# A change to a kernel

A Trainium2 kernel in Tile for eight cores. Each change is traced through the code before it is run; then its result is given, and at the end why.

## The inputs

From the reference program:

~~~python
kernel_name = 'mk_adaln_d1_jaxref_r8_065c93'
~~~

The reference program's inputs, by name, type and shape, before any split over the cores:

~~~text
L0_attn_hidden_states: bfloat16 [4, 1024, 128]
L0_attn_q_a: bfloat16 [16, 128, 64]
L0_attn_q_b: bfloat16 [16, 64, 8]
L0_attn_k_a: bfloat16 [16, 128, 64]
L0_attn_k_b: bfloat16 [16, 64, 8]
L0_attn_v_w: bfloat16 [128, 128]
L0_attn_v_b: bfloat16 [128]
L0_attn_o_w: bfloat16 [128, 128]
L0_attn_o_b: bfloat16 [128]
L0_ffn_gate_w: bfloat16 [128, 8]
L0_ffn_bias: bfloat16 [8]
L0_ffn_up_w: bfloat16 [8, 128, 512]
L0_ffn_up_b: bfloat16 [8, 512]
L0_ffn_down_w: bfloat16 [8, 512, 128]
L0_ffn_down_b: bfloat16 [8, 128]
L0_ffn_sw_up: bfloat16 [128, 512]
L0_ffn_sb_up: bfloat16 [512]
L0_ffn_sw_down: bfloat16 [512, 128]
L0_ffn_sb_down: bfloat16 [128]
L0_c: bfloat16 [4, 128]
L0_wmod: bfloat16 [128, 768]
~~~

## The kernel

This version passes the check below.

~~~python
import numpy as np
import concourse.bass as bass
import concourse.tile as tile
from concourse import mybir
BF = mybir.dt.bfloat16
F32 = mybir.dt.float32
I32 = mybir.dt.int32
AF = mybir.ActivationFunctionType
OP = mybir.AluOpType
AX = mybir.AxisListType
ET = mybir.EngineType
P = 128
NS = 4
H = 16
NE = 8
SCALE = float(1.0 / np.sqrt(8.0))
def input_shard_spec():
    return {
        "L0_attn_hidden_states": (("core_a", "core_b"), None, None),
        "L0_c": (("core_a", "core_b"), None),
    }
def bank_kinds(hf):
    full = []
    if hf == 1:
        for s in range(4):
            for jp in range(2):
                full.append([(s, 2 * jp, 2, 0, 256, 0, False)])
    b = 4 * hf
    own = []
    for jp in range(2):
        own.append([(b, 2 * jp, 2, 0, 256, 0, True)])
    for jp in range(2):
        own.append([(b + 1, 2 * jp, 2, 64, 192, 0, True), (b + 3, 2 * jp, 2, 192, 64, 384, True)])
    own.append([(b + 2, 0, 4, 128, 128, 0, True)])
    kinds = full[:4] + own + full[4:]
    return kinds
def kernel(tc, ins, outs):
    nc = tc.nc
    I = {k[3:]: v for k, v in ins.items()}
    out = outs[0]
    pid = nc.partition_id()
    par = nc.snap(pid % 2, min_val=0, max_val=1)
    mask_np = np.zeros((2, P, 64), np.float32)
    for c in range(2):
        for j in range(64):
            mask_np[c, : 4 * (j // 2) + 2 * c + j % 2 + 1, j] = 1.0
    mask_d = nc.inline_tensor(mask_np, name="maskc")
    with (
        tc.tile_pool(name="const", bufs=1) as cp,
        tc.tile_pool(name="work", bufs=3) as wp,
        tc.tile_pool(name="pt", bufs=8) as ptp,
        tc.tile_pool(name="small", bufs=4) as sp,
        tc.tile_pool(name="ps", bufs=1, space=bass.MemoryType.PSUM) as ps,
    ):
        def bank(b, shape=(P, 512), dt=F32, nb=1):
            return ps.tile(list(shape), dt, name=f"b{b}", offset=2048 * b, bufs=1, tag=f"b{b}_{nb}")
        mcount = [0]
        def tM(shape=(P, 512), dt=F32):
            mcount[0] += 1
            return bank((7, 4)[mcount[0] % 2], shape, dt)
        ms = tc.manual_schedule(engines={ET.PE, ET.DVE, ET.Activation, ET.Pool})
        ms.__enter__()
        ident = cp.tile([P, P], BF, name="ident")
        nc.gpsimd.memset(ident[:], 0.0)
        nc.gpsimd.affine_select(out=ident[:], in_=ident[:], compare_op=OP.not_equal, fill=1.0, base=0, pattern=[[-1, P]], channel_multiplier=1)
        mhalf = cp.tile([P, 4], F32, name="mhalf")
        nc.gpsimd.memset(mhalf[:], -0.5)
        x_sb = cp.tile([P, 2, 4, P], BF, name="x_sb")
        xv = I["attn_hidden_states"][0].rearrange("(f p i) d -> f p i d", f=2, i=4)
        nc.sync.dma_start(out=x_sb[:, 0], in_=xv[0])
        c_col = cp.tile([P, 1], BF, name="c_col")
        nc.scalar.dma_start(out=c_col[:], in_=I["c"].rearrange("o k -> k o"))
        ka = cp.tile([P, 8, P], BF, name="ka")
        nc.sync.dma_start(out=ka[:], in_=I["attn_k_a"].rearrange("h (a i t) r -> (h a) i (t r)", i=8, t=2))
        wmod = cp.tile([P, 768], BF, name="wmod")
        nc.scalar.dma_start(out=wmod[:], in_=I["wmod"][:, :])
        qa = cp.tile([P, 8, P], BF, name="qa")
        nc.sync.dma_start(out=qa[:], in_=I["attn_q_a"].rearrange("h (a i t) r -> (h a) i (t r)", i=8, t=2))
        qb = cp.tile([P, H, 8], BF, name="qb")
        kb = cp.tile([P, H, 8], BF, name="kb")
        for (t_, nm) in ((kb, "attn_k_b"), (qb, "attn_q_b")):
            for h2 in range(2):
                nc.gpsimd.dma_start(out=t_[64 * h2:64 * h2 + 64], in_=I[nm].rearrange("h r e -> r h e"))
        vaug = [cp.tile([P, 4, H, 32], BF, name=f"vaug{f}") for f in range(2)]
        vw = cp.tile([P, P], BF, name="vw")
        nc.sync.dma_start(out=vw[:], in_=I["attn_v_w"][:, :])
        nc.sync.dma_start(out=x_sb[:, 1], in_=xv[1])
        ow = cp.tile([P, P], BF, name="ow")
        nc.sync.dma_start(out=ow[:], in_=I["attn_o_w"][:, :])
        vb_col = cp.tile([P, 1], BF, name="vb_col")
        nc.sync.dma_start(out=vb_col[:], in_=I["attn_v_b"].rearrange("(k o) -> k o", o=1))
        ob_col = cp.tile([P, 1], BF, name="ob_col")
        nc.sync.dma_start(out=ob_col[:], in_=I["attn_o_b"].rearrange("(k o) -> k o", o=1))
        gate_w = cp.tile([P, NE], BF, name="gate_w")
        nc.sync.dma_start(out=gate_w[:], in_=I["ffn_gate_w"][:, :])
        gbias_row = cp.tile([1, NE], BF, name="gbias_row")
        nc.sync.dma_start(out=gbias_row[:], in_=I["ffn_bias"].rearrange("(o e) -> o e", o=1))
        upw = cp.tile([P, NE + 1, 512], BF, name="upw")
        dnw = cp.tile([P, NE + 1, 4, P], BF, name="dnw")
        nc.sync.dma_start(out=upw[:, NE], in_=I["ffn_sw_up"][:, :])
        nc.sync.dma_start(out=dnw[:, NE], in_=I["ffn_sw_down"].rearrange("(p c) d -> p c d", c=4))
        num_np = np.zeros((1, 2, NE, NE), np.float32)
        num_np[0, 0] = np.arange(NE)[None, :]
        num_np[0, 1] = np.arange(NE)[None, :] < np.arange(NE)[:, None]
        num_d = nc.inline_tensor(num_np, name="numc")
        num = cp.tile([1, 2, NE, NE], F32, name="num")
        nc.sync.dma_start(out=num[:], in_=num_d[:, :])
        upb = cp.tile([P, NE + 1, 4], BF, name="upb")
        nc.sync.dma_start(out=upb[:, 0:NE], in_=I["ffn_up_b"].rearrange("e (p c) -> p e c", c=4))
        nc.sync.dma_start(out=upb[:, NE], in_=I["ffn_sb_up"].rearrange("(p c) -> p c", c=4))
        dnb = cp.tile([NE + 1, P], BF, name="dnb")
        nc.sync.dma_start(out=dnb[0:NE], in_=I["ffn_down_b"][:, :])
        nc.sync.dma_start(out=dnb[NE:NE + 1], in_=I["ffn_sb_down"].rearrange("(o d) -> o d", o=1))
        for e in range(0, NE, 2):
            nc.sync.dma_start(out=upw[:, e:e + 2], in_=I["ffn_up_w"][e:e + 2].rearrange("e d i -> d e i"))
            nc.sync.dma_start(out=dnw[:, e:e + 2], in_=I["ffn_down_w"][e:e + 2].rearrange("e (p c) d -> p e c d", c=4))
        ones = cp.tile([P, P], BF, name="ones")
        nc.vector.memset(ones[:], 1.0)
        Wk = cp.tile([P, P], BF, name="Wk")
        Wq = cp.tile([P, 544], BF, name="Wq")
        nc.vector.memset(Wq[:], 0.0)
        def stats(src, n, between=()):
            between = list(between)
            mv = sp.tile([P, n, 2], F32, name="mv")
            sts = []
            for s in range(n):
                st = sp.tile([P, 6], F32, name="st")
                nc.vector.bn_stats(st[:], src[:, s])
                sts.append(st)
            if between:
                between.pop(0)()
            for s in range(n):
                nc.vector.bn_aggr(mv[:, s], sts[s][:])
                if between:
                    between.pop(0)()
            for f_ in between:
                f_()
            r = sp.tile([P, n], F32, name="rstd")
            nc.gpsimd.tensor_scalar(r[:], mv[:, :, 1], 1e-5, None, OP.add)
            nc.gpsimd.tensor_tensor(r[:], r[:], mhalf[:, 0:n], OP.pow)
            return mv, r
        def normalize(src, n, dst, mv, r):
            for s in range(n):
                nc.vector.tensor_scalar(dst[:, s], src[:, s], mv[:, s, 0:1], r[:, s:s + 1], OP.subtract, OP.mult)
        silu = sp.tile([P, 1], F32, name="silu")
        nc.scalar.activation(silu[:], c_col[:], AF.Tanh, scale=0.5)
        silu3 = cp.tile([P, 3], BF, name="silu3")
        def split_silu(k):
            nc.vector.tensor_copy(silu3[:, k:k + 1], silu[:])
        def rest_silu(k):
            nc.vector.tensor_tensor(silu[:], silu[:], silu3[:, k:k + 1], OP.subtract)
        silu_steps = [
            lambda: nc.vector.tensor_scalar(silu[:], silu[:], 0.5, 0.5, OP.mult, OP.add),
            lambda: nc.vector.tensor_tensor(silu[:], silu[:], c_col[:], OP.mult),
            lambda: split_silu(0), lambda: rest_silu(0), lambda: split_silu(1), lambda: rest_silu(1), lambda: split_silu(2),
        ]
        mod = cp.tile([P, 6], F32, name="mod")
        cap1 = cp.tile([P, 2], F32, name="cap1")
        hT = cp.tile([P, 1024], BF, name="hT")
        kT = [cp.tile([P, 512], BF, name=f"kT{f}") for f in range(2)]
        qT = [cp.tile([P, 4, 256], BF, name=f"qT{f}") for f in range(2)]
        vwT = cp.tile([P, P], BF, name="vwT")
        xh = [cp.tile([P, 4, P], BF, name=f"xh{f}") for f in range(2)]
        def to_hT(f, tp, eng):
            for s in range(4):
                for t in range(2):
                    nc.tensor.transpose(tp[64 * t:64 * t + 64, s], xh[f][:, s, t:128:2], ident[:])
            dst = hT[:, 512 * f:512 * f + 512].rearrange("d (p i) -> d i p", i=4)
            n = 4 // len(eng)
            for k, e_ in enumerate(eng):
                d_, t_ = dst[:, n * k:n * k + n], tp[:, n * k:n * k + n]
                if e_ == "act":
                    nc.scalar.activation(d_, t_, AF.Identity, bias=mod[:, 0:1], scale=cap1[:, 0:1])
                else:
                    nc.vector.tensor_scalar(d_, t_, cap1[:, 0:1], mod[:, 0:1], OP.mult, OP.add)
        def copy(eng, dst, src):
            if eng == "act":
                nc.scalar.copy(dst, src)
            else:
                nc.vector.tensor_copy(dst, src)
        def to_kT(f, pt, eng):
            nc.tensor.matmul(pt[:], Wk[:], hT[:, 512 * f:512 * f + 512], start=True, stop=True)
            copy(eng, kT[f][:], pt[:])
        def to_qT(f, jp, pt, eng):
            own = hT[:, 512 * f:512 * f + 512].rearrange("d (p c i) -> d c p i", c=2, i=2)
            for jj in range(2):
                nc.tensor.matmul(pt[:, 256 * jj:256 * jj + 256], Wq[:, 128 * (2 * jp + jj):128 * (2 * jp + jj) + 128], own[:, bass.ds(par, 1)].rearrange("d c p i -> d (c p) i"), start=True, stop=True)
            copy(eng, qT[f][:, 2 * jp:2 * jp + 2].rearrange("p j q -> p (j q)"), pt[:])
        def to_v(f, pt, eng):
            for s in range(4):
                nc.tensor.matmul(pt[:, 128 * s:128 * s + 128], hT[:, 512 * f + 128 * s:512 * f + 128 * s + 128], vwT[:], start=True, stop=True)
            copy(eng, vaug[f][:, :, :, 0:8], pt[:].rearrange("p (s h e) -> p s h e", s=4, h=H))
        def low_rank_T(a_, pt, eng):
            for i in range(8):
                nc.tensor.transpose(pt[:, i], a_[:, i], ident[:])
            aT = wp.tile([P, P, 8], BF, name="aT")
            n = 8 // len(eng)
            for k, e_ in enumerate(eng):
                copy(e_, aT[:, :, n * k:n * k + n].rearrange("r m i -> r i m"), pt[:, n * k:n * k + n])
            return aT
        def combine(aT, b_, pt):
            for h in range(H):
                for t in range(2):
                    nc.tensor.matmul(
                        pt[64 * t:64 * t + 64, 8 * h:8 * h + 8],
                        aT[64 * t:64 * t + 64, 8 * h:8 * h + 8].rearrange("r a i -> r (a i)"),
                        b_[64 * t:64 * t + 64, h], start=True, stop=True)
        mv, r = stats(x_sb[:, 0], 4, silu_steps)
        mask = cp.tile([P, 64], BF, name="mask")
        nc.gpsimd.dma_start(out=mask[:], in_=mask_d[bass.ds(par, 1)].rearrange("o p j -> p (o j)"))
        nc.gpsimd.memset(vaug[0][:], 1.0)
        aTk = low_rank_T(ka, bank(0, (P, 8, P), BF), ["act"])
        mod_ps = bank(5)
        for k in range(6):
            w = wmod[:, 128 * k:128 * k + 128]
            if k < 2:
                for t in range(2):
                    nc.tensor.matmul(mod_ps[64 * t:64 * t + 64, 3 * k:3 * k + 3], w[:, t:128:2], silu3[:], start=True, stop=True)
            else:
                nc.tensor.matmul(mod_ps[:, 3 * k:3 * k + 3], w, silu3[:], start=True, stop=True)
        nc.vector.tensor_reduce(mod[:], mod_ps[:, 0:18].rearrange("p (k t) -> p k t", t=3), AX.X, OP.add)
        nc.vector.tensor_scalar_add(cap1[:], mod[:, 1:5:3], 1.0)
        aTq = low_rank_T(qa, bank(1, (P, 8, P), BF), ["act"])
        normalize(x_sb[:, 0], 4, xh[0], mv, r)
        wk_ps = bank(2)
        combine(aTk, kb, wk_ps)
        nc.vector.tensor_copy(Wk[:], wk_ps[:, 0:P])
        to_hT(0, bank(6, (P, 4, P), BF), ["dve", "act"])
        wq_ps = bank(3)
        combine(aTq, qb, wq_ps)
        nc.vector.tensor_copy(
            Wq[:, 0:544].rearrange("d (j r) -> d j r", r=136)[:, :, 0:P].rearrange("d j (i jj e) -> d j i jj e", i=4, jj=4)[:, :, :, 0],
            wq_ps[:, 0:P].rearrange("d (i j e) -> d j i e", i=4, j=4))
        to_kT(0, bank(7), "act")
        to_qT(0, 0, bank(5), "dve")
        to_qT(0, 1, bank(6), "act")
        tvb = bank(4, (P, P), BF)
        for t in range(2):
            nc.tensor.transpose(tvb[64 * t:64 * t + 64], vw[:, t:128:2], ident[:])
        nc.vector.tensor_copy(vwT[:], tvb[:])
        mv1, r1 = stats(x_sb[:, 1], 4)
        nc.gpsimd.memset(vaug[1][:], 1.0)
        done_q = []
        def prep1():
            to_hT(1, tM((P, 4, P), BF), ["dve"])
            yield 2
            to_qT(1, 0, tM(), "dve")
            yield
            to_qT(1, 1, tM(), "dve")
            done_q.append(1)
            yield
        def prep1b():
            while not done_q:
                yield
            to_kT(1, tM(), "dve")
            yield
            to_v(1, tM(), "dve")
            yield
        gg = cp.tile([P, 2], F32, name="gg")
        owgT = cp.tile([P, P], BF, name="owgT")
        brow = cp.tile([1, 2, P], BF, name="brow")
        gb_bc = cp.tile([P, P], F32, name="gb_bc")
        rank = cp.tile([1, NE], F32, name="rank")
        def late_consts():
            while not done_q:
                yield -1
            sgn = sp.tile([P, 2], F32, name="sgn")
            m2 = mod[:, 2:6:3]
            nc.vector.scalar_tensor_tensor(gg[:], m2, -1.0, m2, OP.mult, OP.max)
            nc.vector.tensor_scalar(sgn[:], m2, 0.0, 2.0, OP.is_ge, OP.mult)
            nc.vector.tensor_scalar_add(sgn[:], sgn[:], -1.0)
            nc.vector.scalar_tensor_tensor(gg[:], gg[:], 0.25, sgn[:], OP.max, OP.mult)
            yield -1
            be = gbias_row[:].unsqueeze(1).to_broadcast([1, NE, NE])
            bo = gbias_row[:].unsqueeze(2).to_broadcast([1, NE, NE])
            above = sp.tile([1, NE, NE], F32, name="above")
            nc.vector.tensor_tensor(above[:], be, bo, OP.is_equal)
            nc.vector.tensor_tensor(above[:], above[:], num[:, 1], OP.mult)
            more = sp.tile([1, NE, NE], F32, name="more")
            nc.vector.tensor_tensor(more[:], be, bo, OP.is_gt)
            nc.vector.tensor_tensor(above[:], above[:], more[:], OP.add)
            nc.vector.tensor_reduce(rank[:], above[:], AX.X, OP.add)
            nc.vector.tensor_scalar(rank[:], rank[:], -1.0, 8.0, OP.mult, OP.add)
            yield -1
            owg = cp.tile([P, P], BF, name="owg")
            nc.vector.tensor_scalar(owg[:], ow[:], gg[:, 0:1], None, OP.mult)
            obg = cp.tile([P, 1], BF, name="obg")
            nc.vector.tensor_tensor(obg[:], ob_col[:], gg[:, 0:1], OP.mult)
            dgb = cp.tile([P, P], BF, name="dgb")
            nc.vector.tensor_scalar(dgb[:], ident[:], gg[:, 1:2], None, OP.mult)
            yield -1
            tp = tM((P, P), BF)
            nc.tensor.transpose(tp[:], owg[:], ident[:])
            nc.vector.tensor_copy(owgT[:], tp[:])
            yield -1
            ps = tM()
            nc.tensor.matmul(ps[0:1, 0:P], vb_col[:], owgT[:], start=True, stop=False)
            nc.tensor.matmul(ps[0:1, 0:P], obg[:], ident[:], start=False, stop=True)
            nc.vector.tensor_copy(brow[:, 0], ps[0:1, 0:P])
            nc.vector.tensor_copy(brow[:, 1], ps[0:1, 0:P])
            yield -1
            ps = tM()
            nc.tensor.matmul(ps[:, 0:P], ones[:], dgb[:], start=True, stop=True)
            nc.vector.tensor_copy(gb_bc[:], ps[:, 0:P])
            yield -1
        Zall = cp.tile([P, 2, 2, H], F32, name="Zall")
        x1 = [cp.tile([P, 2, P], F32, name=f"x1{f}") for f in range(2)]
        h2T = [cp.tile([P, 2, P], BF, name=f"h2T{f}") for f in range(2)]
        wgt = [cp.tile([P, 2, NE], F32, name=f"wgt{f}") for f in range(2)]
        Ytiles = {}
        sel = cp.tile([1, NE], I32, name="sel")
        upb_s = cp.tile([P, NS, 4], BF, name="upb_s")
        wgt_s = [cp.tile([P, 2, NS], F32, name=f"wgt_s{f}") for f in range(2)]
        key = cp.tile([1, NE], F32, name="key")
        srt = cp.tile([1, NE], F32, name="srt")
        ids = []
        pids = []
        def count_used(f):
            used = sp.tile([P, 2, NE], BF, name="used")
            nc.vector.tensor_single_scalar(used[:], wgt[f][:], 0.0, OP.is_gt)
            cnt = tM()
            for t in range(2):
                nc.tensor.matmul(cnt[0:1, 0:NE], ones[:, 0:1], used[:, t], start=(t == 0), stop=(t == 1))
            return cnt
        def route():
            cnt = count_used(0)
            nc.vector.tensor_scalar(key[:], cnt[0:1, 0:NE], 0.5, 16.0, OP.is_ge, OP.mult)
            nc.vector.tensor_tensor(key[:], key[:], rank[:], OP.add)
            nc.vector.max(srt[:], key[:])
            hot = sp.tile([1, NE, NE], F32, name="hot")
            nc.vector.tensor_tensor(hot[:], srt[:].unsqueeze(2).to_broadcast([1, NE, NE]), key[:].unsqueeze(1).to_broadcast([1, NE, NE]), OP.is_equal)
            nc.vector.tensor_tensor(hot[:], hot[:], num[:, 0], OP.mult)
            idf = sp.tile([1, NE], F32, name="idf")
            nc.vector.tensor_reduce(idf[:], hot[:], AX.X, OP.add)
            nc.vector.tensor_copy(sel[:], idf[:])
            yield -2
            for k in range(NS):
                ids.append(nc.values_load(sel[0:1, k:k + 1], engines=(ET.DVE,), min_val=0, max_val=NE - 1))
            for k in range(NS):
                nc.vector.tensor_copy(upb_s[:, k], upb[:, bass.ds(ids[k], 1)].rearrange("p o c -> p (o c)"))
            slot_weights(0)
            yield -1
        accb = [cp.tile([P, 2, P], F32, name=f"accb{f}") for f in range(2)]
        def bias_sum(f):
            wa = sp.tile([P, 2, 16], BF, name="wa")
            nc.vector.tensor_copy(wa[:, :, 0:NE], wgt[f][:])
            nc.vector.memset(wa[:, :, NE:16], 1.0)
            yield -2
            tp = tM((16, 2, P), BF)
            for t in range(2):
                nc.tensor.transpose(tp[:, t], wa[:, t], ident[:])
            waT = sp.tile([16, 2, P], BF, name="waT")
            nc.vector.tensor_copy(waT[:], tp[:])
            yield -1
            ps_ = tM()
            for t in range(2):
                nc.tensor.matmul(ps_[:, 128 * t:128 * t + 128], waT[0:NE + 1, t], dnb[:], start=True, stop=True)
            nc.vector.tensor_copy(accb[f][:], ps_[:, 0:256].rearrange("p (i d) -> p i d", i=2))
            yield
        def slot_weights(f):
            for k in range(NS):
                nc.vector.tensor_copy(wgt_s[f][:, :, k:k + 1], wgt[f][:, :, bass.ds(ids[k], 1)])
        def chain(f):
            yT = wp.tile([P, 4, 256], BF, name="yT")
            for jp in range(2):
                nc.vector.tensor_copy(yT[:, 2 * jp:2 * jp + 2].rearrange("p j q -> p (j q)"), Ytiles[f][jp][:])
            yield 3
            yn = tM((P, 2, 4, P), BF)
            for i2 in range(2):
                for j in range(4):
                    nc.tensor.transpose(yn[:, i2, j], yT[:, j, i2:256:2], ident[:])
                if i2 == 0:
                    yield 1
            ynr = yn[:].rearrange("p t j (i e) -> p t j i e", e=32)
            Z = Zall[:, f].rearrange("p t (i j) -> p t j i", j=4)
            rz = sp.tile([P, 2, 4, 4], F32, name="rz")
            ynat = wp.tile([P, 2, H, 8], BF, name="ynat")
            nc.vector.reciprocal(rz[:].rearrange("p t j i -> p (t j) i"), ynr[:, :, :, :, 8].rearrange("p t j i -> p (t j) i"))
            for t in range(2):
                nc.vector.tensor_tensor(
                    ynat[:, t].rearrange("p (i j) e -> p j i e", j=4), ynr[:, t, :, :, 0:8],
                    rz[:, t].unsqueeze(3).to_broadcast([P, 4, 4, 8]), OP.mult)
            nc.vector.tensor_copy(Zall[:, f, 0].rearrange("p (i j) -> p j i", j=4), ynr[:, 0, :, :, 8])
            nc.vector.tensor_copy(Zall[:, f, 1].rearrange("p (i j) -> p j i", j=4), ynr[:, 1, :, :, 8])
            yield -2
            tp = tM((P, 2, P), BF)
            for t in range(2):
                nc.tensor.transpose(tp[:, t], ynat[:, t].rearrange("p h e -> p (h e)"), ident[:])
            ynT = wp.tile([P, 2, P], BF, name="ynT")
            nc.vector.tensor_copy(ynT[:], tp[:])
            yield 2
            o_ps = tM()
            nc.tensor.matmul(o_ps[:, 0:256], ones[0:1, :], brow[:].rearrange("o i d -> o (i d)"), start=True, stop=False, skip_group_check=True)
            for t in range(2):
                nc.tensor.matmul(o_ps[:, 128 * t:128 * t + 128], ynT[:, t], owgT[:], start=False, stop=(t == 1), skip_group_check=True)
            nc.vector.tensor_tensor(
                x1[f][:], o_ps[:, 0:256].rearrange("p (i d) -> p i d", i=2),
                x_sb[:, f].rearrange("p (c i) d -> p c i d", c=2)[:, bass.ds(par, 1)].rearrange("p c i d -> p (c i) d"), OP.add)
            xh2 = wp.tile([P, 2, P], BF, name="xh2")
            mv, r = stats(x1[f], 2)
            normalize(x1[f], 2, xh2, mv, r)
            yield -4
            tp = tM((P, 2, P), BF)
            for t in range(2):
                nc.tensor.transpose(tp[:, t], xh2[:, t], ident[:])
            nc.vector.tensor_scalar(h2T[f][:], tp[:], cap1[:, 1:2], mod[:, 3:4], OP.mult, OP.add)
            yield -2
            g_ps = tM()
            for t in range(2):
                nc.tensor.matmul(g_ps[:, 8 * t:8 * t + 8], h2T[f][:, t], gate_w[:], start=True, stop=False)
                nc.tensor.matmul(g_ps[:, 8 * t:8 * t + 8], ones[0:1, :], gbias_row[:], start=False, stop=True)
            sc = sp.tile([P, 2, NE], F32, name="sc")
            nc.scalar.activation(sc[:], g_ps[:, 0:16].rearrange("p (i e) -> p i e", i=2), AF.Tanh, scale=0.5)
            nc.vector.tensor_scalar(sc[:], sc[:], 0.5, 0.5, OP.mult, OP.add)
            m8 = sp.tile([P, 2, 8], F32, name="m8")
            for t in range(2):
                nc.vector.max(m8[:, t], sc[:, t])
            den = sp.tile([P, 2], F32, name="den")
            nc.vector.scalar_tensor_tensor(den[:], m8[:, :, 0], 1e-6, m8[:, :, 1], OP.add, OP.add)
            nc.vector.reciprocal(den[:], den[:])
            for t in range(2):
                nc.vector.scalar_tensor_tensor(wgt[f][:, t], sc[:, t], m8[:, t, 1:2], sc[:, t], OP.is_ge, OP.mult)
            nc.vector.tensor_tensor(wgt[f][:], wgt[f][:], den[:].unsqueeze(2).to_broadcast([P, 2, NE]), OP.mult)
            yield -3
            if f == 0:
                yield from route()
                yield from bias_sum(0)
            else:
                slot_weights(1)
                yield
                yield from bias_sum(1)
        banks = [(f, kind, i) for f in range(2) for kind in bank_kinds(f) for i in range(4)]
        groups = []
        pos = 0
        where = {}
        while pos < len(banks):
            n = 2
            for b in range(n):
                where[pos + b] = (len(groups), b)
            groups.append(banks[pos:pos + n])
            pos += n
        pts = {}
        def qk(g):
            grp = groups[g]
            S = bank(2 * (g % 2), (P, 2, 512), nb=2)
            for pc in range(2):
                for b, (f, kind, i) in enumerate(grp):
                    if pc < len(kind):
                        s, j0, nj, q0, n, off, _ = kind[pc]
                        nc.tensor.matmul(
                            S[:, b, off:off + nj * n],
                            kT[s // 4][32 * i:32 * i + 32, 128 * (s % 4):128 * (s % 4) + 128],
                            qT[f][32 * i:32 * i + 32, j0:j0 + nj, q0:q0 + n],
                            start=True, stop=True)
            nb = len(grp)
            PT = ptp.tile([P, 2, 512], BF, name="PT")
            nc.scalar.activation(PT[:, 0:nb], S[:, 0:nb], AF.Exp, scale=SCALE)
            pts[g] = PT
        def masks(g):
            grp = groups[g]
            PT, nb = pts[g], len(groups[g])
            b = 0
            while b < nb:
                geo = [p[2:] for p in grp[b][1]]
                e = b + 1
                while e < nb and [p[2:] for p in grp[e][1]] == geo:
                    e += 1
                for (s, j0, nj, q0, n, off, diag) in grp[b][1]:
                    if diag:
                        v = PT[:, b:e, off:off + nj * n].rearrange("p b (j n) -> p b j n", n=n)[:, :, :, 0:64]
                        nc.vector.tensor_tensor(v, v, mask[:].unsqueeze(1).unsqueeze(1).to_broadcast([P, e - b, nj, 64]), OP.mult)
                b = e
        def pv(q):
            grp = banks[4 * q:4 * q + 4]
            for pc in range(2):
                for jj in range(4):
                    for b, (f, kind, i) in enumerate(grp):
                        if pc < len(kind) and jj < kind[pc][2]:
                            s, j0, nj, q0, n, off, _ = kind[pc]
                            j = j0 + jj
                            if f not in Ytiles:
                                Ytiles[f] = [bank(5), bank(6)]
                            g, b_ = where[4 * q + b]
                            nc.tensor.matmul(
                                Ytiles[f][j // 2][32 * i:32 * i + 32, 256 * (j % 2) + q0:256 * (j % 2) + q0 + n],
                                vaug[s // 4][:, s % 4, 4 * i + j],
                                pts[g][:, b_, off + jj * n:off + jj * n + n],
                                start=(s == 0 and j % 2 == 0), stop=False,
                                skip_group_check=True)
        def step(now, light):
            for item in list(fill):
                if item[1] <= now and (item[3] or not light):
                    try:
                        d = next(item[0]) or 1
                        item[1], item[3] = now + abs(d), d < 0
                        return
                    except StopIteration:
                        fill.remove(item)
        def drain(gen_name):
            for item in list(fill):
                if item[2] == gen_name:
                    for _ in item[0]:
                        pass
                    fill.remove(item)
        n_a = 4 * len(bank_kinds(0))
        lastA = max(g for g, grp in enumerate(groups) if any(b[0] == 0 for b in grp))
        firstB = min(g for g, grp in enumerate(groups) if any(b[0] == 1 for b in grp))
        fill = [[prep1(), 1, "prep1", False], [prep1b(), 1, "prep1b", False], [late_consts(), 1, "late", True]]
        acc = [cp.tile([P, 2, P], F32, name=f"acc{f}") for f in range(2)]
        mine = [cp.tile([P, 2, P], BF, name=f"mine{f}") for f in range(2)]
        every = [cp.tile([P, 8, 256], BF, name=f"every{f}") for f in range(2)]
        ndown = [0]
        nup = [0]
        def expert(f, e):
            h2f = h2T[f][:].rearrange("d i t -> d (i t)")
            hact = wp.tile([P, 4, 256], BF, name="hact")
            k = nup[0]
            nup[0] += 1
            for c2 in range(2):
                U = bank((2 * k + c2) % 4, (P, 2, 256))
                for c1 in range(2):
                    c = 2 * c2 + c1
                    if e is None:
                        w = upw[:, NE, c:512:4]
                    else:
                        w = upw[:, bass.ds(pids[e], 1), c:512:4].rearrange("d o i -> d (o i)")
                    nc.tensor.matmul(U[:, c1], w, h2f, start=True, stop=True)
                for c1 in range(2):
                    c = 2 * c2 + c1
                    b_ = upb[:, NE, c:c + 1] if e is None else upb_s[:, e, c:c + 1]
                    nc.scalar.activation(hact[:, c], U[:, c1], AF.Gelu, bias=b_)
            return hact
        def expert_down(f, e, hact):
            d_ps = bank(5 + ndown[0] % 2)
            ndown[0] += 1
            for c in range(4):
                for t in range(2):
                    w = dnw[:, NE, c] if e is None else dnw[:, bass.ds(pids[e], 1), c].rearrange("p o d -> p (o d)")
                    nc.tensor.matmul(d_ps[:, 128 * t:128 * t + 128], hact[:, c, 128 * t:128 * t + 128], w, start=(c == 0 and t == 0), stop=(c == 3 and t == 1), skip_group_check=True)
            if e is None:
                nc.vector.tensor_tensor(acc[f][:], d_ps[:, 0:256].rearrange("p (i d) -> p i d", i=2), accb[f][:], OP.add)
            else:
                for t in range(2):
                    nc.vector.scalar_tensor_tensor(acc[f][:, t], d_ps[:, 128 * t:128 * t + 128], wgt_s[f][:, t, e:e + 1], acc[f][:, t], OP.mult, OP.add)
        def finish_half(f):
            mx = sp.tile([P, 2], F32, name="mx")
            nc.vector.tensor_reduce(mx[:], acc[f][:], AX.X, OP.max, apply_absolute_value=True)
            nc.vector.tensor_scalar_add(mx[:], mx[:], 1e-5)
            nc.vector.reciprocal(mx[:], mx[:])
            for t in range(2):
                nc.vector.scalar_tensor_tensor(acc[f][:, t], acc[f][:, t], mx[:, t:t + 1], gb_bc[:], OP.mult, OP.mult)
            nc.vector.tensor_tensor(mine[f][:], acc[f][:], x1[f][:], OP.add)
            with tc.collective(replica_groups=[list(range(8))], shared_outs=[every[f][:]], sems=1) as cc:
                (recv,) = cc.sems
                cc.remote_dma_broadcast_einops(every[f][:], mine[f][:].rearrange("p i d -> p (i d)"), remote_sem=recv, repeat="R p f -> S p R f")
                cc.wait_inc(recv, 16, acquire=[every[f][:]])
            nc.sync.dma_start(
                out=out.rearrange("b (f p c i) d -> f p b (c i d)", f=2, c=2, i=2)[f],
                in_=every[f][:].rearrange("p (b c) x -> p b (c x)", c=2))
        G = len(groups)
        for g in range(2):
            qk(g)
        to_v(0, bank(7), "dve")
        masks(0)
        normalize(x_sb[:, 1], 4, xh[1], mv1, r1)
        nq = 0
        nqa = len(bank_kinds(0))
        def pv_upto(g):
            nonlocal nq
            while 4 * nq < len(banks) and where[4 * nq + 3][0] <= g:
                pv(nq)
                nq += 1
                if nq == nqa:
                    fill.insert(0, [chain(0), now[0], "chain", False])
                    step(now[0], False)
        hacts = {}
        def U(f, e):
            hacts[f, e] = expert(f, e)
        def D(f, e):
            expert_down(f, e, hacts.pop((f, e)))
        now = [0]
        own1 = min(g for g, grp in enumerate(groups) if any(b[0] == 1 and b[1][0][0] >= 4 for b in grp))
        for g in range(G):
            now[0] = g
            if g + 2 == firstB:
                drain("prep1")
            if g + 2 == own1:
                drain("prep1b")
            if g + 2 < G:
                qk(g + 2)
            if g + 1 < G:
                masks(g + 1)
            if g == G - 1:
                for nme in ("late", "chain"):
                    drain(nme)
                U(0, None)
            nq0 = nq
            pv_upto(g - 1)
            if g > 0:
                step(g, nq > nq0)
        pv_upto(G - 1)
        for k in range(NS):
            pids.append(nc.values_load(sel[0:1, k:k + 1], engines=(ET.PE,), min_val=0, max_val=NE - 1))
        c1 = chain(1)
        def C(n=1):
            for _ in range(n):
                next(c1)
        C()
        U(0, 0)
        D(0, None)
        C(2)
        U(0, 1)
        C()
        D(0, 0)
        U(0, 2)
        C()
        D(0, 1)
        U(0, 3)
        C()
        U(1, None)
        D(0, 2)
        C()
        U(1, 0)
        D(0, 3)
        C(2)
        U(1, 1)
        C(2)
        D(1, None)
        D(1, 0)
        U(1, 2)
        finish_half(0)
        D(1, 1)
        U(1, 3)
        D(1, 2)
        D(1, 3)
        finish_half(1)
        ms.__exit__(None, None, None)
~~~

## The check

Each version is built for the chip and then run in the instruction-level simulator with its race detector on. The run must end, and the outputs must be finite and agree with the reference within bounds. A version can fail by a data race, a semaphore race, a deadlock, NaN or inf, wrong values, a read of memory that it has not written, or a refusal by the build. The simulator fills memory that was never written with NaN and refuses most reads of bytes that still belong to an earlier tile. Tile gives a tile its slot at its first write; tiles of one tag take their slots in the order in which the code first writes them, while other ready work may be reordered; a deadlock over slots is found when the kernel is built. The race detector takes semaphore waits and drains, with what follows from them, as order. Queue order serves between TensorE's matmuls and transposes, except in the row-tile case below; on another engine it does not order a compute instruction's write after an earlier compute instruction's read, whatever the distance. It also counts as data races, when nothing orders them, two engines on one PSUM bank and 32-partition quadrant, reads included; two matmuls from different row tiles of one tiling mode into one bank and quadrant; and two Pool instructions in which different Q7 cores both read or both write the same 16 partitions, the cores being counted from each operand's start partition. A wait on an engine's compute instruction covers its earlier compute instructions. Most reads of SBUF or PSUM bytes last written under another tensor's name are refused, padding included.

## Change 1, to the kernel above

~~~diff
--- before.py
+++ after.py
@@ -45,6 +45,9 @@
         for j in range(64):
             mask_np[c, : 4 * (j // 2) + 2 * c + j % 2 + 1, j] = 1.0
     mask_d = nc.inline_tensor(mask_np, name="maskc")
+    own_t = 4 * np.arange(P)[None, :, None] + 2 * np.arange(2)[:, None, None] + np.arange(2)[None, None, :]
+    cap_np = np.where(np.arange(512)[None, None, None, :] <= own_t[..., None], 3e38, -3e38).astype(np.float32)
+    cap_d = nc.inline_tensor(cap_np.reshape(2, P, 1024), name="capc")
     with (
         tc.tile_pool(name="const", bufs=1) as cp,
         tc.tile_pool(name="work", bufs=3) as wp,
@@ -383,6 +386,16 @@
             nc.vector.tensor_copy(Zall[:, f, 0].rearrange("p (i j) -> p j i", j=4), ynr[:, 0, :, :, 8])
             nc.vector.tensor_copy(Zall[:, f, 1].rearrange("p (i j) -> p j i", j=4), ynr[:, 1, :, :, 8])
             yield -2
+            yield from after_attention(f, ynat)
+            if f == 0:
+                yield from route()
+                yield from bias_sum(0)
+            else:
+                slot_weights(1)
+                yield
+                yield from bias_sum(1)
+            yield from check(f)
+        def after_attention(f, ynat):
             tp = tM((P, 2, P), BF)
             for t in range(2):
                 nc.tensor.transpose(tp[:, t], ynat[:, t].rearrange("p h e -> p (h e)"), ident[:])
@@ -422,13 +435,86 @@
                 nc.vector.scalar_tensor_tensor(wgt[f][:, t], sc[:, t], m8[:, t, 1:2], sc[:, t], OP.is_ge, OP.mult)
             nc.vector.tensor_tensor(wgt[f][:], wgt[f][:], den[:].unsqueeze(2).to_broadcast([P, 2, NE]), OP.mult)
             yield -3
+        flags = [cp.tile([1, 2], I32, name=f"flags{f}") for f in range(2)]
+        def check(f):
+            za = sp.tile([P, 2, H], F32, name="za")
+            bad = sp.tile([P, 1], F32, name="bad")
+            badb = sp.tile([P, 1], BF, name="badb")
+            nc.vector.tensor_single_scalar(za[:], Zall[:, f], 1e-30, OP.is_ge)
+            nc.vector.scalar_tensor_tensor(za[:], Zall[:, f], 1e30, za[:], OP.is_le, OP.mult)
+            nc.vector.tensor_reduce(bad[:], za[:], AX.XY, OP.add)
+            nc.vector.tensor_single_scalar(badb[:], bad[:], 2 * H - 0.5, OP.is_lt)
+            yield -2
+            cnt = count_used(f) if f == 1 else tM()
+            nc.tensor.matmul(cnt[0:1, 16:17], ones[:, 0:1], badb[:], start=True, stop=True)
+            fl = sp.tile([1, 2], F32, name="fl")
             if f == 0:
-                yield from route()
-                yield from bias_sum(0)
+                nc.vector.tensor_single_scalar(fl[:, 0:1], srt[:, NS:NS + 1], 16.0, OP.is_ge)
             else:
-                slot_weights(1)
-                yield
-                yield from bias_sum(1)
+                late = sp.tile([1, NE], F32, name="latee")
+                nc.vector.tensor_scalar(late[:], key[:], srt[:, NS - 1:NS], None, OP.is_lt)
+                nc.vector.scalar_tensor_tensor(late[:], cnt[0:1, 0:NE], 0.5, late[:], OP.is_ge, OP.mult)
+                nc.vector.tensor_reduce(fl[:, 0:1], late[:], AX.X, OP.max)
+            nc.vector.tensor_single_scalar(fl[:, 1:2], cnt[0:1, 16:17], 0.5, OP.is_ge)
+            nc.vector.tensor_tensor(fl[:, 0:1], fl[:, 0:1], fl[:, 1:2], OP.max)
+            nc.vector.tensor_copy(flags[f][:], fl[:])
+            yield -1
+        def exact_attention(f):
+            cap = cp.tile([P, 2, 512], F32, name="cap", tag="cap")
+            nc.gpsimd.dma_start(out=cap[:].rearrange("p i k -> p (i k)"), in_=cap_d[bass.ds(par, 1)].rearrange("o p k -> p (o k)"))
+            ynat = wp.tile([P, 2, H, 8], BF, name="ynat_s", bufs=1)
+            for h in range(H):
+                i, j = h // 4, h % 4
+                for t in range(2):
+                    sc = wp.tile([P, 2, 512], F32, name="sc_s", bufs=1)
+                    for kh in range(f + 1):
+                        ps_ = bank(kh)
+                        nc.tensor.matmul(ps_[:], qT[f][32 * i:32 * i + 32, j, t:256:2], kT[kh][32 * i:32 * i + 32, :], start=True, stop=True)
+                        if kh == f:
+                            nc.vector.tensor_tensor(sc[:, kh], ps_[:], cap[:, t], OP.min)
+                        else:
+                            nc.vector.tensor_copy(sc[:, kh], ps_[:])
+                    nb = sp.tile([P, 1], F32, name="nb")
+                    nc.vector.tensor_reduce(nb[:], sc[:, 0:f + 1], AX.XY, OP.max)
+                    nc.vector.tensor_scalar(nb[:], nb[:], -SCALE, None, OP.mult)
+                    pe = wp.tile([P, 2, 512], BF, name="pe_s", bufs=1)
+                    nc.scalar.activation(pe[:, 0:f + 1], sc[:, 0:f + 1], AF.Exp, scale=SCALE, bias=nb[:])
+                    zz = sp.tile([P, 1], F32, name="zz")
+                    nc.vector.tensor_reduce(zz[:], pe[:, 0:f + 1], AX.XY, OP.add)
+                    nc.vector.reciprocal(zz[:], zz[:])
+                    y_ps = bank(6)
+                    for kh in range(f + 1):
+                        tp = bank(2 + kh, (P, 4, P), BF)
+                        for b in range(4):
+                            nc.tensor.transpose(tp[:, b], pe[:, kh, 128 * b:128 * b + 128], ident[:])
+                        pT = wp.tile([P, 4, P], BF, name="pT_s", bufs=2)
+                        nc.vector.tensor_copy(pT[:], tp[:])
+                        for b in range(4):
+                            nc.tensor.matmul(y_ps[:, 0:8], pT[:, b], vaug[kh][:, b, h, 0:8], start=(kh == 0 and b == 0), stop=(kh == f and b == 3))
+                    nc.vector.tensor_scalar(ynat[:, t, h], y_ps[:, 0:8], zz[:], None, OP.mult)
+            return ynat
+        def slow_half(f):
+            slow = nc.values_load(flags[f][0:1, 0:1], min_val=0, max_val=1)
+            with tc.If(slow != 0, preferred_fallthrough_block=False):
+                unsafe = nc.values_load(flags[f][0:1, 1:2], min_val=0, max_val=1)
+                with tc.If(unsafe != 0) as cmp:
+                    ynat = exact_attention(f)
+                    for _ in after_attention(f, ynat):
+                        pass
+                    for _ in bias_sum(f):
+                        pass
+                    expert_down(f, None, expert(f, None))
+                    for e in range(NE):
+                        expert_down(f, e, expert(f, e, True), True)
+                with cmp.Else():
+                    for k in range(NS, NE):
+                        r = nc.values_load(sel[0:1, k:k + 1], engines=(ET.PE, ET.DVE), min_val=0, max_val=NE - 1)
+                        pids.append(r)
+                        ub = sp.tile([P, 4], BF, name="ub")
+                        wb = sp.tile([P, 2], F32, name="wb")
+                        nc.vector.tensor_copy(ub[:], upb[:, bass.ds(r, 1)].rearrange("p o c -> p (o c)"))
+                        nc.vector.tensor_copy(wb[:].unsqueeze(2), wgt[f][:, :, bass.ds(r, 1)])
+                        expert_down(f, len(pids) - 1, expert(f, len(pids) - 1, bias=ub), w2=wb)
         banks = [(f, kind, i) for f in range(2) for kind in bank_kinds(f) for i in range(4)]
         groups = []
         pos = 0
@@ -511,7 +597,7 @@
         every = [cp.tile([P, 8, 256], BF, name=f"every{f}") for f in range(2)]
         ndown = [0]
         nup = [0]
-        def expert(f, e):
+        def expert(f, e, static=False, bias=None):
             h2f = h2T[f][:].rearrange("d i t -> d (i t)")
             hact = wp.tile([P, 4, 256], BF, name="hact")
             k = nup[0]
@@ -520,28 +606,39 @@
                 U = bank((2 * k + c2) % 4, (P, 2, 256))
                 for c1 in range(2):
                     c = 2 * c2 + c1
-                    if e is None:
-                        w = upw[:, NE, c:512:4]
+                    if e is None or static:
+                        w = upw[:, NE if e is None else e, c:512:4]
                     else:
                         w = upw[:, bass.ds(pids[e], 1), c:512:4].rearrange("d o i -> d (o i)")
                     nc.tensor.matmul(U[:, c1], w, h2f, start=True, stop=True)
                 for c1 in range(2):
                     c = 2 * c2 + c1
-                    b_ = upb[:, NE, c:c + 1] if e is None else upb_s[:, e, c:c + 1]
+                    if bias is not None:
+                        b_ = bias[:, c:c + 1]
+                    elif e is None or static:
+                        b_ = upb[:, NE if e is None else e, c:c + 1]
+                    else:
+                        b_ = upb_s[:, e, c:c + 1]
                     nc.scalar.activation(hact[:, c], U[:, c1], AF.Gelu, bias=b_)
             return hact
-        def expert_down(f, e, hact):
+        def expert_down(f, e, hact, static=False, w2=None):
             d_ps = bank(5 + ndown[0] % 2)
             ndown[0] += 1
             for c in range(4):
                 for t in range(2):
-                    w = dnw[:, NE, c] if e is None else dnw[:, bass.ds(pids[e], 1), c].rearrange("p o d -> p (o d)")
+                    w = dnw[:, NE if e is None else e, c] if e is None or static else dnw[:, bass.ds(pids[e], 1), c].rearrange("p o d -> p (o d)")
                     nc.tensor.matmul(d_ps[:, 128 * t:128 * t + 128], hact[:, c, 128 * t:128 * t + 128], w, start=(c == 0 and t == 0), stop=(c == 3 and t == 1), skip_group_check=True)
             if e is None:
                 nc.vector.tensor_tensor(acc[f][:], d_ps[:, 0:256].rearrange("p (i d) -> p i d", i=2), accb[f][:], OP.add)
             else:
                 for t in range(2):
-                    nc.vector.scalar_tensor_tensor(acc[f][:, t], d_ps[:, 128 * t:128 * t + 128], wgt_s[f][:, t, e:e + 1], acc[f][:, t], OP.mult, OP.add)
+                    if w2 is not None:
+                        w_ = w2[:, t:t + 1]
+                    elif static:
+                        w_ = wgt[f][:, t, e:e + 1]
+                    else:
+                        w_ = wgt_s[f][:, t, e:e + 1]
+                    nc.vector.scalar_tensor_tensor(acc[f][:, t], d_ps[:, 128 * t:128 * t + 128], w_, acc[f][:, t], OP.mult, OP.add)
         def finish_half(f):
             mx = sp.tile([P, 2], F32, name="mx")
             nc.vector.tensor_reduce(mx[:], acc[f][:], AX.X, OP.max, apply_absolute_value=True)
@@ -628,10 +725,14 @@
         D(1, None)
         D(1, 0)
         U(1, 2)
+        slow_half(0)
         finish_half(0)
         D(1, 1)
         U(1, 3)
         D(1, 2)
         D(1, 3)
+        for _ in c1:
+            pass
+        slow_half(1)
         finish_half(1)
         ms.__exit__(None, None, None)
~~~

### Trace

1. Hunks in order.
 - Hunk 1 adds `own_t`, `cap_np` (2,128,2,512) and the DRAM constant `cap_d` (2,128,1024).
 - Hunk 2 splits `chain`. Its end now runs `after_attention`, then route, bias or slot weights, then `check(f)`.
 - Hunk 3 adds `flags`, `check`, `exact_attention` and `slow_half`. New tags are `flags0`, `flags1`, `cap`, `ynat_s`, `sc_s`, `pe_s`, `pT_s` and small `sp` tiles; banks are 0 to 3, 5, 6 and the `tM` pair 7 and 4.
 - Hunks 4 and 5 give `expert` and `expert_down` static indices, a bias operand and a weight operand.
 - Hunk 6 calls `slow_half(0)` before `finish_half(0)`. It exhausts `c1` and calls `slow_half(1)` before `finish_half(1)`.

2. Does the split alter how far `c1` has run when `D(1, None)` reads `accb[1]`? The calls before it are C(), C(2), C() four times, C(2), C(2): 1+2+1+1+1+1+2+2 = 11. The yields of `chain(1)` are 3, 1, -2 in `chain`; 2, -4, -2, -3 in `after_attention`; one after `slot_weights(1)`; -2, -1 and a plain one in `bias_sum`. That is 11, and the last follows the write of `accb[1]`. `check(1)` is left over and is consumed by `for _ in c1: pass`, before `slow_half(1)` reads `flags[1]`. The count holds.

3. Is `flags[0]` written before `slow_half(0)`? `chain(0)` ends with `check(0)`, and `drain("chain")` at `g == G - 1` runs it out. `srt` and `key` come from `route()`, earlier in the same generator. Both elements of `fl` are written before `tensor_copy(flags[f][:], fl[:])`. That closes.

4. `check` operands. `Zall[:, f]` is [P,2,16], both `t` halves written in `chain`. `za` becomes 1 where 1e-30 <= Z <= 1e30. The `AX.XY` sum is 32 when all is well, and 32 < 31.5 is false, so `badb` is 0. A NaN in Z would compare false and raise the flag. `bad` is F32, so the reduction does not accumulate in low precision; `badb` is only a comparison result.

5. PSUM in `check`. For f=0 a fresh `tM()` gets only column 16 and only column 16 is read. For f=1 `count_used` fills columns 0 to 7, then `cnt[0:1, 16:17]` is written with `start=True`. Does this destroy the counts? The Trainium skill's PSUM page says such a matmul clears status bits over the bank, not data, and the count group has already stopped. The counts stay readable. Both matmuls use 128 rows, so no row-tile pair arises.

6. Flag values. Keys are 16 times used plus a rank from 1 to 8. `srt[:, 4:5] >= 16` means a fifth used expert. The version before the change evaluates only four slots and agrees with the reference, so on these inputs a fifth used expert of real weight is unlikely. For f=1, `late` marks keys below the fourth largest, with count >= 0.5. Both tests match the slots that `ids` selects, so the flags should be zero. Even when set, the branch adds the remaining four experts with their true weights.

7. Extra `tM` calls shift the 7/4 alternation by one for `chain(1)`. Could that strand a tile? `prep1`, `prep1b` and `late` are drained by then, so only `c1` and the branch arm that reruns `after_attention` and `bias_sum` take `tM` tiles, each read before the next but one. The tag dependency orders the rest.

8. `hact` slots. At `slow_half(0)` the live tiles are (1,1) and (1,2); (1,0) was consumed by `D(1, 0)`. `wp` has three slots, so one is free. In the branch each `expert` is followed at once by its `expert_down`: nine times in one arm, four in the other. Must the second one wait for (1,1), whose reader `D(1, 1)` comes after the branch? Slots are taken from a free pool, so the slot just released serves again. Under a strict rotation the build would find a cycle, but a free pool is what is described. At `slow_half(1)` no `hact` is live.

9. `exact_attention` sizes. `cap` 4096 B, `sc_s` 4096, `pe_s` 2048, `pT_s` 2 x 1024, `ynat_s` 512 at most. About 12 KiB is added to a total whose largest parts are `ptp` 16 KiB, `upw` and `dnw` 9 KiB each, and `vaug` and `every` 8 KiB each. That stays far below the limit, about 208 KiB by the SBUF page.

10. `exact_attention` trips.
 - h=0, t=0, f=0: row group 0 writes `bank(0)`, DVE takes the minimum with `cap[:, 0]`, then a maximum, an Exp with bias `nb`, transposes into `bank(2)`, a copy, and four matmuls into `bank(6)`.
 - h=4 changes to row group 32. The next tile on bank 0 waits for DVE's read of the old one, which itself waited for the old matmul; two row tiles cannot overlap there.
 - h=15, f=1: `kh` 0 and 1 use banks 0 and 1, then 2 and 3. `sc[:, 0:2]` and `pe[:, 0:2]` are fully written. The accumulation starts at kh=0, b=0 and stops at kh=1, b=3, and the transposes between go to another bank.

11. Are the numbers of that path right? Query column 2p+t is token 4p+2c+t, which is `own_t`. Key column k of `kT` is token k, as `hT` is stored in `(p i)` order. `vaug[kh][:, b, h, 0:8]` is key block b of head 4i+j. Masked scores become about -3e38 and, scaled by 0.354, stay finite before Exp gives 0. No Pool compute touches PSUM here; `cap` is loaded by a Pool DMA indexed with `par`, the same form as the mask load.

12. Else arm. `r` is loaded on PE and DVE; DVE uses it for `ub` and `wb`, PE through `pids[len(pids) - 1]`. `pids` grows to 8 and, for f=1, to 12, yet the index always names the entry just appended. Later `D(1, 1)` uses `pids[1]`, loaded before the branch, so no register defined only inside a branch is read outside. `ub` is read by ACT as a [P,1] BF bias, as `upb_s` was; `wb` is [P,2] F32.

13. Ordering across the branches. `acc[0]`, `x1[0]`, `wgt[0]` and `accb[0]` may be rewritten inside, and `finish_half(0)` reads them afterwards. `If` is a discrete scheduling unit and Tile supplies the semaphores. No collective sits inside, so cores that branch differently only arrive at different times. The `values_load` without engines and `preferred_fallthrough_block` rest on builder code not printed.

14. Weighing. No certain fault was found. The riskiest new access is the `hact` allocation inside the branch while (1,1) and (1,2) are live; it closes by the free third slot and the paired `expert_down(f, e, expert(f, e, True), True)`. The residual risk is a build-time cycle over slots or a branch under the manual schedule that the builder refuses. The forecast is a pass.

Verdict before the run: it passes the check (chance of passing: 66 in 100).

### Result

The version deadlocked.

~~~text
concourse.bass_interp.DeadlockException: Deadlock detected!
Tile hact_2232 (needed by I-1357, BassTileConditionalBlock from kernel.py::498) is waiting for a slot of tag 'hact' (without tag= or offset=, a tile's tag is its name) of pool 'work' (bufs=3); only 2 of that tag's slots are held (by hact_1291, hact_1332), but this control-flow block can't start until as many are free as its body uses.
If the tiles on a line above must be live at the same time, raise bufs= for their tag or give some of them another tag.
Core 0, ins I-2578, InstTensorReduce from kernel.py::644 deadlocked waiting for instruction I-2427, InstTensorScalarPtr from kernel.py::641 to complete in instruction I-2578
Core 0, ins I-2578, InstTensorReduce from kernel.py::644 deadlocked waiting for instruction I-2575, InstTensorScalarPtr from kernel.py::641 to complete in instruction I-2578
Core 0, ins I-2578, InstTensorReduce from kernel.py::644 deadlocked waiting for instruction I-2252, InstTensorTensor from kernel.py::632 to complete in instruction I-2578
Core 0, ins I-2578, InstTensorReduce from kernel.py::644 deadlocked waiting for instruction I-1357, BassTileConditionalBlock from kernel.py::498 to start in instruction I-2578
Core 0, ins I-2579, InstTensorScalarPtr from kernel.py::645 deadlocked waiting for instruction I-2578, InstTensorReduce from kernel.py::644 to complete in instruction I-2579
Core 0, ins I-2580, InstReciprocal from kernel.py::646 deadlocked waiting for instruction I-2579, InstTensorScalarPtr from kernel.py::645 to complete in instruction I-2580
Core 0, ins I-2581, InstTensorScalarPtr from kernel.py::648 deadlocked waiting for instruction I-2427, InstTensorScalarPtr from kernel.py::641 to complete in instruction I-2581
Core 0, ins I-2581, InstTensorScal
~~~

## Trying a fix

The message says that `hact_2232`, needed by the conditional block I-1357, waits on tag `hact`: of three slots `hact_1291` and `hact_1332` hold two, and the block cannot start until all that its body uses are free. Before `slow_half(0)`, `U(1, 1)` and `U(1, 2)` have run; `D(1, 1)` and `D(1, 2)`, their readers, come after it. The held tiles are likely these two. One slot is free, but each arm calls `expert` repeatedly. Step 8 counted within the arm, not at its entry. I-2578 then waits for I-1357; the message is cut later. The added call `slow_half(0)` at that place sets this off. A repair must give all three branch calls slots that nothing outside holds. A separate tag does so for both halves and leaves the expert order alone.

~~~diff
--- before.py
+++ after.py
@@ -504,7 +504,7 @@
                     for _ in bias_sum(f):
                         pass
-                    expert_down(f, None, expert(f, None))
+                    expert_down(f, None, expert(f, None, tag="hact_s"))
                     for e in range(NE):
-                        expert_down(f, e, expert(f, e, True), True)
+                        expert_down(f, e, expert(f, e, True, tag="hact_s"), True)
                 with cmp.Else():
                     for k in range(NS, NE):
@@ -515,5 +515,5 @@
                         nc.vector.tensor_copy(ub[:], upb[:, bass.ds(r, 1)].rearrange("p o c -> p (o c)"))
                         nc.vector.tensor_copy(wb[:].unsqueeze(2), wgt[f][:, :, bass.ds(r, 1)])
-                        expert_down(f, len(pids) - 1, expert(f, len(pids) - 1, bias=ub), w2=wb)
+                        expert_down(f, len(pids) - 1, expert(f, len(pids) - 1, bias=ub, tag="hact_s"), w2=wb)
         banks = [(f, kind, i) for f in range(2) for kind in bank_kinds(f) for i in range(4)]
         groups = []
@@ -598,7 +598,7 @@
         ndown = [0]
         nup = [0]
-        def expert(f, e, static=False, bias=None):
+        def expert(f, e, static=False, bias=None, tag="hact"):
             h2f = h2T[f][:].rearrange("d i t -> d (i t)")
-            hact = wp.tile([P, 4, 256], BF, name="hact")
+            hact = wp.tile([P, 4, 256], BF, name="hact", tag=tag)
             k = nup[0]
             nup[0] += 1
~~~

At both entries every `hact_s` slot is free, and the other tags in which the branch takes a new tile have no tile whose reader comes after it, since `c1` stands at its eleventh yield at the first entry and is exhausted at the second. Three slots of 2048 B add 6 KiB, which together with the branch's own tiles stays well under 208 KiB. What remains is a second fault that the deadlock hid: registers for the loads, the manual schedule inside nested branches, or an ordering complaint. These are less likely than a pass. Chance of passing: 77 in 100.

The patched version passed the check.

The run confirms that a tag of its own lets the block start, so the patch cures the fault for the check; the patched version was not run on a chip. It keeps the expert order and both arms, and gives up 6 KiB per partition. At `slow_half(1)` no `hact` tile is live, so that call's separate need for the tag was not tested alone, nor was any smaller number of slots. The run does not show whether either arm was taken on these inputs, so it says little about the values that the arms compute.

## Why change 1 failed

The deciding rule is the message's own: a control-flow block "can't start until as many are free as its body uses". The message does not print that count. It is not the number of tiles, since nine in one arm pass with three slots in the patched version; it is more than the one slot that was free.

`D(1, 1)` and `D(1, 2)` cannot run ahead of the block to release theirs. They write bank tiles of the tags `b5_1` and `b6_1`, as its body does, and tiles of one tag are first written in code order.

Before the change no block stood between a write and a read of `hact`. Each expert needed only one slot at its own first write, and at most three were live.

On a chip. The build stops while the instructions are being ordered, so no program exists and nothing reaches a chip.

The trace in hindsight. Step 8 went wrong. It found the two live tiles and the single free slot, then closed with "a free pool is what is described": that slot was to serve each `expert` and `expert_down` pair in turn. This assumes that free slots matter only tile by tile inside the branch, and not already at the block's entry.

Step 13 called an `If` a discrete scheduling unit. Applied to step 8, that puts the question at the block's entry, where the releases still stand behind it in the code. Step 14 named this allocation the riskiest access and a cycle over slots as a residual risk, but closed it on the same assumption. Step 13 also says that `finish_half(0)` reads `wgt[0]` and `accb[0]`; of the four tiles named there it reads only `acc[0]` and `x1[0]`, which has no part in the deadlock.

To carry over. When a conditional block is inserted between the write and the read of tiles of a shared tag, compare the slots left free at that point with what the block's body uses. Where they are too few and the holders are released only after the block, give the body its own tag, raise `bufs=`, or move the block past the releases.
